# A change to a kernel

A Trainium2 kernel in raw Bass. Each change is traced through the code before it is run; then its result is given, and at the end why.

## The inputs

From the reference program:

~~~python
kernel_name = 'mk_macaron_d1_jaxref_r4_7463c1'
~~~

The reference program's inputs, by name, type and shape:

~~~text
L0_attn_x: float32 [4, 1024, 256]
L0_attn_Wq: float32 [256, 256]
L0_attn_bq: float32 [256]
L0_attn_Wk: float32 [256, 256]
L0_attn_bk: float32 [256]
L0_attn_Wv: float32 [256, 256]
L0_attn_bv: float32 [256]
L0_attn_Wo: float32 [256, 256]
L0_attn_bo: float32 [256]
L0_attn_J_attn: float32 [16, 16, 16]
L0_attn_lambda_attn: float32 []
L0_ffn_Wg: float32 [256, 8]
L0_ffn_W_in: float32 [8, 256, 1024]
L0_ffn_W_out: float32 [8, 512, 256]
~~~

## The kernel

This version passes the check below. Parts that the changes do not touch are left out, as marked.

~~~python
from contextlib import ExitStack
import concourse.bass as bass
from concourse import mybir
F32 = mybir.dt.float32
F32R = mybir.dt.float32r
BF16 = mybir.dt.bfloat16
I32 = mybir.dt.int32
ALU = mybir.AluOpType
ACT = mybir.ActivationFunctionType
AX = mybir.AxisListType
P = 128
BATCH, SEQ, D = 4, 1024, 256
TOK = BATCH * SEQ
NT = TOK // P
KD = D // P
EXP, TOPK, FF = 8, 2, 512
CAP = 1280
ST = CAP // P
# ... lines 19 to 21 left out
ROW = 264
LN_EPS = 1e-5
CHUNKS = [(0, 512), (512, 512), (1024, 256)]
class Kit:
# ... lines 26 to 33 left out
    def part(self, eng):
# ... lines 35 to 43 left out
    def sems_until(self, ctx, prefix, names):
        some = [ctx.enter_context(self.nc.semaphore(f"{prefix}_{n}")) for n in names.split()]
# ... lines 46 to 51 left out
    def sem(self, name):
        return self.ctx.enter_context(self.nc.semaphore(name))
# ... lines 54 to 67 left out
    link.done = 0
# ... lines 69 to 86 left out
        "stats": kit.sb("stats", [P, NT, 6]),
# ... lines 88 to 90 left out
HEADS, HD = 16, 16
GH = 4
NG = HEADS // GH
HP = 32
HV = HD + 1
PACK = 6 * HD
KT = SEQ // P
QC = 512
def tile_stats(nc, c, t):
    return nc.vector.bn_stats(c["stats"][:].rearrange("p t s -> p (t s)")[:, bass.ds(t * 6, 6)], c["x"][:, bass.ds(t * D, D)])
def load_x(kit, c, sp, x_dram):
    xv = x_dram.rearrange("(t p) d -> p t d", p=P)
    n = NT // 4
    for q in range(4):
        sp.dma_start(c["x"][:, q * n * D:(q + 1) * n * D].rearrange("p (t d) -> p t d", d=D),
                     xv[:, q * n:(q + 1) * n, :]).then_inc(c["x_in"][q], 16)
def clear_aside(c, sp, sum_dram):
    sp.wait_ge(c["blank_ready"], 1)
    for q in range(2):
        sp.dma_start(sum_dram[TOK + q * CAP // 2:TOK + (q + 1) * CAP // 2, :].rearrange("(p j) c -> p (j c)", p=P), c["blank"][:]).then_inc(c["zeroed"], 16)
def build_constants(kit, c, pool, link):
    nc = kit.nc
    nc.gpsimd.memset(c["blank"][:], 0.0).then_inc(c["blank_ready"], 1)
# ... lines 114 to 116 left out
    link(nc.gpsimd.affine_select(out=c["ident"][:], in_=c["ident"][:], compare_op=ALU.not_equal, fill=1.0,
                                 base=0, pattern=[[-1, P]], channel_multiplier=1))
    link(nc.gpsimd.affine_select(out=c["before_bf"][:], in_=c["before_bf"][:], compare_op=ALU.is_ge, fill=0.0,
                                 base=-1, pattern=[[1, P]], channel_multiplier=-1))
    link(nc.gpsimd.affine_select(out=c["mask"][:, QC - P:], in_=c["mask"][:, QC - P:], compare_op=ALU.is_ge,
                                 fill=MASKED, base=0, pattern=[[-1, P]], channel_multiplier=1))
    link(nc.gpsimd.iota(c["rank_i"][:], pattern=[[-1, EXP]], base=EXP, channel_multiplier=0))
    link(nc.gpsimd.tensor_copy(c["rank"][:], c["rank_i"][:]))
    link(nc.gpsimd.affine_select(out=c["before_tile"][:], in_=c["before_tile"][:], compare_op=ALU.is_ge, fill=0.0,
                                 base=-1, pattern=[[1, NK]], channel_multiplier=-1))
    link(nc.gpsimd.iota(c["spots_i"][:], pattern=[[1, P]], base=0, channel_multiplier=0))
    link(nc.gpsimd.tensor_copy(c["spots"][:], c["spots_i"][:]))
    link(nc.gpsimd.iota(c["lane_i"][:], pattern=[[0, 1]], base=0, channel_multiplier=1))
    link(nc.gpsimd.tensor_copy(c["lane"][:], c["lane_i"][:]))
# ... lines 131 to 137 stand in the diff
    link(nc.vector.tensor_scalar(mean, mean, 0.5, None, ALU.mult))
    link(nc.vector.tensor_tensor(a, me, mo, ALU.subtract))
    link(nc.vector.tensor_tensor(a, a, a, ALU.mult))
# ... lines 141 to 146 stand in the diff
    link(nc.vector.tensor_tensor(b, b, ve, ALU.mult))
    link(nc.vector.tensor_scalar(b, b, -0.5, 1.5, ALU.mult, ALU.add))
    link(nc.vector.tensor_tensor(rstd, a, b, ALU.mult))
NIN, NOUT = KD * 2 * FF, KF * D
W_PARTS = [(z * NIN // 2, (z + 1) * NIN // 2) for z in range(2)] + [(NIN, NIN + NOUT)]
def expert_weights(kit, ctx, r):
    sb = lambda n, dt=F32: kit.sb(f"e{r}_{n}", [P, NIN + NOUT], dt, ctx)
    whole = lambda n: kit.sb(f"e{r}_{n}", [P, SLOTS], I32, ctx)
    return {"raw": sb("w_raw"), "hi": [sb(f"w_hi{u}", F32R) for u in range(2)], "lo": [sb(f"w_lo{u}", F32R) for u in range(2)],
# ... lines 156 to 161 left out
def gather_slots(pool, held, xn_dram, e, j):
    at = e * ST + j
    pool.indirect_dma_start(held["slots"][e % 2][:, j * ROW:(j + 1) * ROW], None, xn_dram,
                            bass.IndirectOffsetOnAxis(ap=held["token"][:, at:at + 1], axis=0)).then_inc(held["slots_in"][e % 2][chunk_of(j)], 16)
# ... lines 166 to 171 left out
def route(kit, c, r, x_dram, wg_dram, w_in_dram, w_out_dram, xn_dram, sum_dram, held):
    nc, x, wg = kit.nc, c["x"], c["wg"]
    CH, G = 2, NT // 4
    U = NT // CH
    PIECES = 4
    N = NK // PIECES
    HALVES = [slice(0, U), slice(U, NT)] if r == 0 else [slice(0, NT)]
    with ExitStack() as ctx:
        sb = lambda n, s, dt=F32: kit.sb(f"r{r}_{n}", s, dt, ctx)
        ps = lambda n, s: kit.ps(f"r{r}_{n}", s, ctx)
        mean, rstd = sb("mean", [P, NT]), sb("rstd", [P, NT])
        tmp = [sb(f"tmp{i}", [P, NT]) for i in range(3)]
# ... lines 184 to 206 left out
        stats_done = kit.sem(f"r{r}_stats_done")
# ... lines 208 to 211 left out
        with nc.Block() as block:
# ... lines 213 to 239 left out
                for j in range(FIRST_TILES):
                    gather_slots(nc.gpsimd, held, xn_dram, 0, j)
            @block.vector
# ... lines 243 to 250 stand in the diff
                for part, tiles in enumerate(HALVES):
                    if r == 0:
                        for t in range(NT)[tiles]:
                            if t % (NT // 4) == 0:
                                dve.wait_ge(c["x_in"][t // (NT // 4)], 16)
                            tile_stats(nc, c, t).then_inc(stats_done, 1)
                        dve.wait_ge(stats_done, tiles.stop)
                    normalize(tiles, part)
                dve.wait_ge(c["made"], 1)
                def choose(i):
                    tiles = slice(i * U, (i + 1) * U)
# ... lines 262 to 278 left out
                    nc.vector.tensor_copy(hot_bf[:, :, tiles, :], hot[:, :, tiles, :]).then_inc(hot_ready, 1)
# ... lines 280 to 340 left out
            def _(act):
                if r == 0:
                    nc.scalar.dma_start(c["wg"][:], wg_dram.rearrange("(k p) e -> p k e", p=P)).then_inc(c["wg_in"], 16)
                def roots(part):
                    tiles = HALVES[part]
# ... lines 346 to 352 left out
                def taken(g):
                    act.wait_ge(lgT_done, g + 1)
                    if g >= 2:
                        act.wait_ge(logits_done, g - 1)
                    nc.scalar.copy(lgT[g % 2][:], lgT_ps[0:EXP, :]).then_inc(lgT_ready, 1)
# ... lines 358 to 448 left out
def experts(kit, c, r, w_in_dram, w_out_dram, xn_dram, sum_dram, held, out_dram):
    nc = kit.nc
    with ExitStack() as ctx:
        sb = lambda n, s, dt=F32: kit.sb(f"e{r}_{n}", s, dt, ctx)
        ps = lambda n, s: kit.ps(f"e{r}_{n}", s, ctx)
        w_raw, w_hi, w_lo = held["raw"], held["hi"], held["lo"]
# ... lines 455 to 466 left out
        o_ps = [ps(f"o{u}", [P, 512]) for u in range(2)]
# ... lines 468 to 485 left out
        with nc.Block() as block:
# ... lines 487 to 497 left out
            def _(pool):
                last_row = nc.gpsimd.to_reg(TOK + CAP - 1)
                def send(e, ci):
                    c0, n = CHUNKS[ci]
                    for j in range(c0 // P, (c0 + n) // P):
                        pool.wait_ge(res_ready, e * ST + j + 1 + RES0)
                        kit.part(pool)
                        at = e * ST + j
# ... lines 506 to 641 left out
            def _(pe):
                pe.sem_inc(s_lo_done, 1)
                pe.sem_inc(res_ready, RES0)
                def transposes(e, u, tile, ci):
# ... lines 646 to 648 left out
                    for j in range(n // P):
                        for k in range(KD):
                            at = (c0 // P + j) * ROW + k * P
# ... lines 652 to 706 left out
U_HALF = QC // P
FIRST_LATER = SEQ // QC
ALL_HALVES = BATCH * SEQ // QC
def projections(kit, ctx, w):
    sb = lambda n, s, dt=F32: kit.sb(f"q_{n}", s, dt, ctx)
    proj = {"w": w, "loads": 3 + 2 * KD + 2 + 1,
            "hi": sb("w_hi", [P, PROJ_W + KD * P], F32R), "lo": sb("w_lo", [P, PROJ_W + KD * P], F32R),
            "bias": sb("bias", [P, 3, KD]), "mean": sb("mean", [P, NT]), "rstd": sb("rstd", [P, NT]),
            "vals": sb("vals", [P, NG, U_HALF, GH, HV]),
            "tq_hi": sb("tq_hi", [P, QC], F32R), "tq_lo": sb("tq_lo", [P, QC], F32R),
            "bv": sb("bv", [P, D]), "lam": sb("lam", [P, 1])}
    proj["in"], proj["split"] = kit.sems("q", "w_in w_split")
    proj["x_in"] = kit.sems("q_x_in", "0 1 2 3")
    return proj
def wt(a, m, k, e0, n):
    return a[:, (m * KD + k) * D + e0:(m * KD + k) * D + e0 + n]
# ... lines 723 to 725 left out
HALF, OUTS = GH * HD, 2 * 16
# ... lines 727 to 739 left out
def load_projections(eng, proj):
    w, loaded = proj["w"], proj["in"]
# ... lines 742 to 751 left out
def load_group(eng, group, packs, v_dram, gi, sem):
    qp, kp, vg = group
    rows = packs.rearrange("n a (r j) c -> n (a r) (j c)", j=GH)[bass.ds(gi, 1), :, :]
    for t, to, at, n in ((qp, 0, 0, 4 * HD), (qp, 4 * HD, 0, 2 * HD), (kp, 0, 4 * HD, 2 * HD), (kp, 2 * HD, 4 * HD, 4 * HD)):
        eng.dma_start(t[to:to + n, :, :].rearrange("p j c -> p (j c)").bitcast(F32),
                      rows[:, at:at + n, :].rearrange("o p c -> (o p) c")).then_inc(sem, 16)
    eng.dma_start(vg[:].rearrange("p t h c -> p (t h c)"), v_dram[gi, :, :, :].rearrange("p t c -> p (t c)")).then_inc(sem, 16)
# ... lines 759 to 762 left out
def project(kit, c, passing, proj, sum_dram, packs, v_dram, group, group_in):
    nc, x = kit.nc, c["x"]
    U = QC // P
    with ExitStack() as ctx:
        sb = lambda n, s, dt=F32: kit.sb(f"q_{n}", s, dt, ctx)
        ps = lambda n, s: kit.ps(f"q_{n}", s, ctx)
        mean, rstd, vals, raw = proj["mean"], proj["rstd"], proj["vals"], proj["raw"]
        tmp = [sb(f"tmp{i}", [P, NT]) for i in range(3)]
        w_hi, w_lo, bias, bv, lam = (proj[n] for n in ("hi", "lo", "bias", "bv", "lam"))
        stage = [sb(f"stage{u}", [P, D]) for u in range(U)]
        x_hi, x_lo = ([sb(f"{n}{u}", [P, KD, QC], F32R) for u in range(2)] for n in ("x_hi", "x_lo"))
        full = {n: [sb(f"{n}{u}", [P, QC]) for u in range(KD)] for n in ("q", "tq", "t", "k", "tk")}
        tq_hi, tq_lo = ([proj[n], sb(f"{n}1", [P, QC], F32R)] for n in ("tq_hi", "tq_lo"))
# ... lines 776 to 779 left out
        v_ps = [ps(f"v{u}", [P, QC]) for u in range(2)]
        (stats_done, v_ready, root_ready, root_done, normed, tposed, x_hi_done, x_lo_done,
         y_done, full_done, hi_done, lo_done, tq_rest, t_done, t_read, v_done, v_read, v_out, pool_lo) = kit.sems_until(
# ... lines 783 to 788 stand in the diff
            @block.sync
            def _(sp):
                rows = lambda a: a.rearrange("p (t d) -> p t d", d=D)
                def reload(b):
                    sp.dma_start(rows(x[:])[:, b * BT:(b + 1) * BT, :],
                                 sum_dram[b * SEQ:(b + 1) * SEQ, :].rearrange("(t p) d -> p t d", p=P)).then_inc(proj["x_in"][b], 16)
                reload(0)
                load_projections(sp, proj)
                for b in range(1, BATCH):
                    reload(b)
                for sem, n in ((pool_lo, 6), (tq_rest, 2), (lo_done, 2), (t_read, 2), (full_done, 8), (v_out, 16)) + tuple((out, OUTS) for out in q_out + k_out):
                    sp.sem_inc(sem, n)
                for i in HALVES:
                    for g in range(KD):
                        sp.wait_ge(pool_lo, 6 + (i + 1) * 6 - (3 if g == 0 else 0))
                        send_pack(sp, packs, pack[g], i, g, slice(K_HI, 8), k_out[g])
                        sp.wait_ge(lo_done, 2 + (i + 1) * 2 - (1 if g == 0 else 0))
# ... lines 806 to 815 stand in the diff
                pool.wait_ge(v_ready, 1)
                nc.gpsimd.memset(vals[:, :, :, :, HD:HD + 1], 1.0).then_inc(v_ready, 1)
                pool.wait_ge(v_ready, 2)
                nc.gpsimd.memset(group[1][PACK:PACK + 1, :, :].bitcast(F32), 1.0).then_inc(v_ready, 1)
# ... lines 820 to 823 left out
                            pool.wait_ge(hi_done, i * 10 + g * 5 + (1, 3, 4)[n])
                            nc.gpsimd.tensor_tensor(pack[g][:, lo, :], full[name][g][:], pack[g][:, hi, :].bitcast(F32),
                                                    ALU.subtract).then_inc(pool_lo, 1)
# ... lines 827 to 840 stand in the diff
                    for u in range(U):
                        t = i * U + u
                        nc.vector.tensor_scalar(stage[u][:], x[:, bass.ds(t * D, D)],
                                                mean[:, bass.ds(t, 1)], rstd[:, bass.ds(t, 1)],
                                                ALU.subtract, ALU.mult).then_inc(normed, 1)
                def x_rest(i, half):
                    dve.wait_ge(x_hi_done, i + 1)
                    nc.vector.tensor_tensor(x_lo[half][:], tp[:], x_hi[half][:].bitcast(F32), ALU.subtract).then_inc(x_lo_done, 1)
                def splits(i, g):
                    for n, (name, to) in enumerate((("q", pack[g][:, Q_HI, :]), ("tq", tq_hi[g][:]),
                                                    ("k", pack[g][:, K_HI, :]), ("tk", pack[g][:, TK_HI, :]))):
                        dve.wait_ge(full_done, 8 + i * 8 + g * 4 + n + 1)
                        if name in "qk":
                            kit.part(dve)
                            dve.wait_ge((q_out if name == "q" else k_out)[g], OUTS + i * OUTS)
# ... lines 856 to 869 left out
                def body():
                    for half in range(2):
                        i = half
# ... lines 873 to 890 stand in the diff
                nc.vector.tensor_scalar(proj["bias"][:, 2, :], proj["bias"][:, 0, :], 0.25, None, ALU.mult).then_inc(proj["split"], 1)
# ... lines 892 to 898 stand in the diff
                    act.wait_ge(root_ready, done)
                    ts = slice(b0 * BT, b1 * BT)
                    nc.scalar.activation(rstd[:, ts], tmp[2][:, ts], ACT.Sqrt).then_inc(root_done, 1)
                def x_high(i, half):
                    act.wait_ge(tposed, i + 2)
                    nc.scalar.copy(x_hi[half][:], tp[:]).then_inc(x_hi_done, 1)
                def body():
                    for half in range(2):
                        i = half
                        for g in range(KD):
                            if g == 1 and i + 1 < FIRST_LATER:
                                x_high(i + 1, 1 - half)
                            for m in range(2):
                                n = g * 2 + m
                                names = (("q", "tq"), ("k", "tk"))[m]
                                act.wait_ge(y_done, i * 4 + n + 1)
# ... lines 915 to 925 left out
                act.wait_ge(proj["in"], proj["loads"] * 16)
# ... lines 927 to 931 left out
            def _(pe):
# ... lines 933 to 935 left out
                def split_product(out, terms, last_sem):
                    for z, (a, b) in enumerate(terms):
                        last = nc.tensor.matmul(out, a, b, start=(z == 0), stop=(z == len(terms) - 1))
                    last.then_inc(last_sem, 1)
# ... lines 940 to 959 left out
                def values(i, half, u):
                    pe.wait_ge(v_read, i * U + u + 1)
                    split_product(v_ps[u % 2][:, 0:D], [(a[half][:, k, u * P:(u + 1) * P], wt(b, 2, k, 0, D)) for k in range(KD)
                                                        for a, b in ((x_hi, w_hi), (x_lo, w_hi), (x_hi, w_lo))], v_done)
                def body():
                    for half in range(2):
                        i = half
                        go_on = i + 1 < FIRST_LATER
# ... lines 968 to 985 left out
def attend(kit, c, proj, sum_dram, packs, v_dram, o_dram, inv_dram, bo_dram, group, group_in):
    nc, x = kit.nc, c["x"]
    GROUPS = BATCH * NG
    NB = 3
# ... lines 990 to 996 left out
    NS = len(STEPS)
    UNITS = [(0, 0), (3, 0), (1, 0), (4, 0), (2, 0), (5, 0), (4, 1), (6, 0), (5, 1), (7, 0), (6, 1), (7, 1)]
    NU = len(UNITS)
    with ExitStack() as ctx:
        sb = lambda n, s, dt=F32: kit.sb(f"a_{n}", s, dt, ctx)
        ps = lambda n, s: kit.ps(f"a_{n}", s, ctx)
        tiles = [group] + [group_tiles(kit, ctx, u) for u in range(1, NB)]
# ... lines 1004 to 1007 left out
        neg = [c["stats"][:].rearrange("p t s -> p (t s)")[0:KT, 0:P].bitcast(F32R), sb("neg1", [KT, P], F32R)[:]]
        o_sb = [sb(f"o_sb{u}", [P, QC]) for u in range(2)]
        w_hi, w_lo, bias, bv, lam, vals, tq_hi, tq_lo = (proj[n] for n in ("hi", "lo", "bias", "bv", "lam", "vals", "tq_hi", "tq_lo"))
        x_hi, x_lo = (sb(n, [P, KD, QC], F32R) for n in ("x_hi", "x_lo"))
# ... lines 1012 to 1017 left out
        NM = 3
        m_ps = [ps(f"m{u}", [P, QC]) for u in range(NM)]
        o_ps = ps("o", [P, QC])
# ... lines 1021 to 1023 left out
        (normed, tposed, x_hi_done, x_rest, y_done, full_done, xh_in, high, low, t_done, t_full, v_done, v_read, v_out, q_out, k_out, blank) = kit.sems(
            "b", "normed tposed x_hi_done x_rest y_done full_done xh_in high low t_done t_full v_done v_read v_out q_out k_out blank")
        x_back = kit.sems("b_x_back", "0 1 2 3")
        loaded = [group_in] + kit.sems("a_loaded", "1 2")
# ... lines 1028 to 1033 left out
        SHARE = [2] * (NS * GH)
        Q, PER_GROUP, LEAD, LAG = NS * GH, GH * NU, NU, 4
        assert len(SHARE) == Q and sum(SHARE) == PER_GROUP
        EVENTS, after_units = [], [0]
        for k in range(GROUPS * PER_GROUP + LAG):
            if k < GROUPS * PER_GROUP:
# ... lines 1040 to 1042 left out
            after_units.append(len(EVENTS))
        def events(g, q):
            first = PER_GROUP * (g + 1) + LEAD + sum(SHARE[:q])
            at = lambda units: after_units[min(units, len(after_units) - 1)]
# ... lines 1047 to 1056 stand in the diff
            what = IN_GROUP[g % 2].get(q) if 0 <= g < HOSTS else None
            return [what[:1] + (half_in(g),) + what[1:]] if what else []
        def first_events():
            some = []
            for at, event in enumerate(EVENTS[:after_units[PER_GROUP + LEAD]]):
                some += [what[:1] + (FIRST_LATER,) + what[1:] for what in IN_FIRST.get(at, ())]
                some.append(event)
            return some
        ORDER = first_events()
        for g in range(GROUPS):
            for q in range(Q):
                ORDER += events(g, q) + project_at(g, q)
        def kind(event):
            return event[0] if type(event[0]) is str else "turn" if event[2] is None else "max"
        BANK, BEFORE, used = {}, {}, [(-NM, None)] * NM
        for at, event in enumerate(ORDER):
            u = min(range(NM), key=lambda z: used[z][0])
            BANK[event], BEFORE[event] = u, used[u][1]
            used[u] = (at + (4 if kind(event) in "xytv" else 0), event)
        def bank(event):
            return BANK[event]
        def nth(i, g=0):
            return (i - FIRST_LATER) * KD + g
        def groups(body):
            for g in range(GROUPS):
                body(g, g % NB)
        with nc.Block() as block:
            @block.sync
            def _(sp):
# ... lines 1086 to 1093 stand in the diff
                    sp.wait_ge(low, nth(i, g) * 5 + 4)
                    send_pack(sp, packs, pack, i, g, slice(K_HI, 8), k_out)
# ... lines 1096 to 1102 stand in the diff
                    load_half(sp, xh, sum_dram, i, xh_in)
                def all_out(i):
# ... lines 1105 to 1122 stand in the diff
                for q in range(4):
                    rows = slice(q * TOK // 4, (q + 1) * TOK // 4)
                    sp.dma_start(x[:, q * NT // 4 * D:(q + 1) * NT // 4 * D].rearrange("p (t d) -> p t d", d=D),
                                 sum_dram[rows, :].rearrange("(t p) d -> p t d", p=P)).then_inc(x_back[q], 16)
                for g in range(HOSTS, GROUPS - NB):
                    next_groups(g, g % NB)
                for ch in range(2):
                    sp.wait_ge(stored[ch], OUT0 + (GROUPS - NG) * 16)
                sp.dma_start(sums, of_heads(o_dram)[0:EARLY // 2, HD, :, :]).then_inc(sums_in, 16)
# ... lines 1132 to 1134 left out
                for ch in range(2):
                    sp.wait_ge(stored[ch], OUT0 + GROUPS * 16)
            @block.gpsimd
            def _(pool):
# ... lines 1139 to 1141 left out
                pool.sem_inc(made, 1)
                def split(i, g, some):
                    for z, (order, whole, hi, lo) in enumerate(some):
                        nc.gpsimd.tensor_copy(hi, whole).then_inc(high, 1)
                    for z, (order, whole, hi, lo) in enumerate(some):
                        pool.wait_ge(high, nth(i, g) * 5 + order + 1)
                        nc.gpsimd.tensor_tensor(lo, whole, hi.bitcast(F32), ALU.subtract).then_inc(low, 1)
                def queries(i, g):
                    if nth(i, g):
                        pool.wait_ge(q_out, nth(i, g) * OUTS)
                    pool.wait_ge(full_done, nth(i, g) * 4 + 2)
                    split(i, g, ((0, full[1], tq_hi[:], tq_lo[:]), (1, full[0], pack[:, Q_HI, :], pack[:, Q_LO, :])))
                def keys(i, g):
                    if nth(i, g):
                        pool.wait_ge(k_out, nth(i, g) * OUTS)
                    pool.wait_ge(full_done, nth(i, g) * 4 + 4)
                    split(i, g, ((2, full[2], pack[:, K_HI, :], pack[:, K_LO, :]), (3, full[3], pack[:, TK_HI, :], pack[:, TK_LO, :])))
                def tangents(i, g):
                    pool.wait_ge(t_full, nth(i, g) + 1)
                    split(i, g, ((4, full[1], pack[:, T_HI, :], pack[:, T_LO, :]),))
                def rest_of_half(i, g):
                    queries(i, g)
                    keys(i, g)
                    tangents(i, g)
                BO_FROM, BO_TILES = HOSTS + 1, NT // (GROUPS - HOSTS - 2) // 2
                xv = x[:].rearrange("p (t d) -> p t d", d=D)
                def add_bo(g, n):
                    t0 = ((g - BO_FROM) * 2 + n) * BO_TILES
                    if g == BO_FROM and n == 0:
                        pool.wait_ge(bo_in, 16)
                    pool.wait_ge(x_back[t0 // (NT // 4)], 16)
# ... lines 1173 to 1183 stand in the diff
                            if z == 0:
                                pool.wait_ge(weighed, 2 + g * NS * GH + (s + 1) * GH)
                                kit.part(pool)
                            block_w = wts[(u * NS + s) % 2][:, :, col:col + P]
                            nc.gpsimd.affine_select(out=block_w, in_=block_w, compare_op=ALU.is_ge, fill=0.0, base=0,
                                                    pattern=[[0, GH], [1, P]], channel_multiplier=-1).then_inc(cleared, 1)
                        if s == 1:
                            if g < HOSTS:
                                rest_of_half(half_in(g), g % 2)
                            elif BO_FROM <= g < GROUPS - 1:
                                for n in range(2):
                                    add_bo(g, n)
                groups(body)
# ... lines 1197 to 1203 stand in the diff
                        dve.wait_ge(xh_in, (i - FIRST_LATER) * 16)
                    for u in range(U_HALF):
                        t = i * U_HALF + u
# ... lines 1207 to 1228 stand in the diff
                    dve.wait_ge(maxed, m + 1)
                    width = (qt + 1) * P - part * QC if part or qt < 4 else QC
                    top, products = parts[h % 2][:, qt, part:part + 1], m_ps[at][:, 0:width]
                    if (qt + 1) * P == part * QC + width:
                        kit.part(dve)
                        nc.vector.tensor_tensor_reduce(products, products, c["mask"][:, QC - width:], 1.0, MASKED,
                                                       ALU.add, ALU.max, top).then_inc(max_read, 1)
                    else:
                        nc.vector.reduce_max(top, products, AX.X).then_inc(max_read, 1)
                    if z == NU - 1:
                        dve.wait_ge(max_read, m + 1)
# ... lines 1240 to 1255 stand in the diff
            def _(act):
                act.sem_inc(mixed, 2)
                def negate(n, h):
                    act.wait_ge(turned, n * GH + h + 1 + 2)
                    if h >= 2:
                        act.wait_ge(row_in[h - 2], (n + 1) * 16)
                    elif n:
                        act.wait_ge(row_in[h + 2], n * 16)
                    nc.scalar.activation(neg[h % 2], m_ps[bank((n, h, None))][0:KT, 0:P], ACT.Copy, scale=-1.0).then_inc(negated, 1)
                def row(n, h):
                    act.wait_ge(negated, n * GH + h + 1)
                    nc.scalar.dma_start(qp[n % NB][PACK:PACK + 1, h, :].bitcast(F32), neg[h % 2].bitcast(F32)).then_inc(row_in[h], 16)
                def take(g, ch):
                    act.wait_ge(mixed, 2 + g * NS + (2, 6)[ch])
                    act.wait_ge(stored[ch], OUT0 + g * 16)
                    nc.scalar.copy(o_sb[ch][:], o_ps[:]).then_inc(o_taken, 1)
# ... lines 1272 to 1275 left out
                def queries_or_keys(i, g, m, at):
                    act.wait_ge(y_done, nth(i, g) * 2 + m + 1)
                    if m == 0:
                        if nth(i, g):
                            act.wait_ge(low, nth(i, g) * 5)
                        nc.scalar.activation(full[0], m_ps[at][:], ACT.Identity, bias=bias[:, 2, g:g + 1], scale=0.25).then_inc(full_done, 1)
                    else:
                        nc.scalar.activation(full[2], m_ps[at][:], ACT.Identity, bias=bias[:, 1, g:g + 1]).then_inc(full_done, 1)
                    nc.scalar.activation(full[2 * m + 1], m_ps[at][:], ACT.Tanh, bias=bias[:, m, g:g + 1]).then_inc(full_done, 1)
                def tangents(i, g, at):
# ... lines 1286 to 1294 stand in the diff
                def body(g, u):
                    for s in range(NS):
                        for j in range(GH):
                            q = s * GH + j
                            act.wait_ge(scored, g * NS * GH + q + 1)
# ... lines 1300 to 1307 left out
                            for n, h, z in (events(g, q - 1) if q else events(g - 1, Q - 1) if g else []):
# ... lines 1309 to 1324 left out
            def _(pe):
                pe.sem_inc(weighed, 2)
                pe.sem_inc(o_taken, 1)
                def free_bank(event):
                    last = BEFORE[event]
                    if last is None:
                        return
                    what = kind(last)
                    if what == "turn":
                        pe.wait_ge(negated, last[0] * GH + last[1] + 1)
                    elif what == "max":
                        pe.wait_ge(max_read, last[0] * PER_GROUP + last[1] * NU + last[2] + 1)
                    elif what == "x":
                        pe.wait_ge(x_rest, nth(*last[1:]) + 1)
                    elif what == "y":
                        pe.wait_ge(full_done, nth(*last[1:3]) * 4 + last[3] * 2 + 2)
# ... lines 1341 to 1347 stand in the diff
                    return last
                def turn_x(i, k, at):
                    pe.wait_ge(normed, (i - FIRST_LATER + 1) * U_HALF)
                    for u in range(U_HALF):
                        last = nc.tensor.transpose(m_ps[at][:, u * P:(u + 1) * P], xh[:, u * D + k * P:u * D + (k + 1) * P], c["ident"][:])
                    last.then_inc(tposed, 1)
                def queries_or_keys(i, g, m, at):
                    if (g, m) == (0, 0):
                        pe.wait_ge(x_rest, nth(i + 1))
                    split_product(m_ps[at][:], [(wt(a, m, k, g * P, P), b[:, k, :]) for k in range(KD)
                                                for a, b in ((w_hi, x_hi), (w_hi, x_lo), (w_lo, x_hi))]).then_inc(y_done, 1)
# ... lines 1359 to 1371 stand in the diff
                def max_unit(n, h, z):
                    qt, part = UNITS[z]
                    if (h, z) == (0, 0):
                        pe.wait_ge(loaded[n % NB], (n // NB + 1) * NL * 16)
                    free_bank((n, h, z))
                    width = (qt + 1) * P - part * QC if part or qt < 4 else QC
                    stream = max(width, 2 * P)
                    nc.tensor.matmul(m_ps[bank((n, h, z))][:, 0:stream], qp[n % NB][0:PACK, h, qt * P:(qt + 1) * P],
                                     kp[n % NB][0:PACK, h, part * QC:part * QC + stream], start=True, stop=True).then_inc(maxed, 1)
                def turn(n, h):
                    pe.wait_ge(topped, n * GH + h + 1)
                    free_bank((n, h, None))
                    nc.tensor.transpose(m_ps[bank((n, h, None))][0:KT, 0:P], tops[h % 2][:], c["ident"][:]).then_inc(turned, 1)
# ... lines 1385 to 1392 left out
                def score(g, u, s, j):
# ... lines 1394 to 1397 left out
                    pe.wait_ge(weighed, g * NS * GH + q + 1)
                    for kt, col, q0, w, lead in blocks:
                        at = ch * QC + q0
# ... lines 1401 to 1403 left out
                def mix(g, u, s, blocks, done):
                    ch = STEPS[s][0]
                    for kt, col, q0, w, lead in blocks:
# ... lines 1407 to 1410 left out
                        for j in range(GH):
                            pe.wait_ge(weighed, 2 + g * NS * GH + s * GH + j + 1)
                            last = nc.tensor.matmul(o_ps[j * HP:j * HP + HV, q0:q0 + w], vg[u][:, kt, j, :],
                                                    wts[(u * NS + s) % 2][:, j, col:col + w], start=(kt == 0),
                                                    stop=(kt == ch * 4 + 2), skip_group_check=True)
# ... lines 1416 to 1421 stand in the diff
                            to_come = events(g, q)
                            ahead(to_come[:1])
                            score(g, u, s, j)
                            ahead(to_come[1:2])
                            if s:
                                blocks = STEPS[s - 1][1]
                                when = {1: (3,), 2: (1, 3), 3: (2, 3)}[len(blocks)]
                                part = {j_: blocks[n:n + 1] if n + 1 < len(when) else blocks[n:] for n, j_ in enumerate(when)}.get(j)
                                if part:
                                    mix(g, u, s - 1, part, j == 3)
                            ahead(to_come[2:])
# ... lines 1433 to 1439 stand in the diff
    nc, x = kit.nc, c["x"]
    U = QC // P
    with ExitStack() as ctx:
        wo = kit.sb("p_wo", [P, KD, D], F32, ctx)
        sums = kit.sb("p_sums", [P, QC], F32, ctx)
        o, inv, mean = ([kit.sb(f"p_{n}{u}", [P, KD, QC], F32, ctx) for u in range(2)] for n in ("o", "inv", "mean"))
        NY = U
        y_ps = [kit.ps(f"p_y{u}", [P, QC], ctx) for u in range(NY)]
        wo_in, sums_in, inverted, inv_out, averaged, y_done, y_read, stats_done = kit.sems(
            "p", "wo_in sums_in inverted inv_out averaged y_done y_read stats_done")
        o_in = kit.sems("p_o_in", "0 1")
        NL = KD * 2
        assert BATCH * HEADS * SEQ == P * QC
        with nc.Block() as block:
            @block.sync
            def _(sp):
                sp.dma_start(sums[EARLY:, :], of_heads(o_dram)[EARLY // 2:, HD, :, :]).then_inc(sums_in, 16)
# ... lines 1457 to 1460 left out
                def load(b, half):
                    sp.wait_ge(averaged, b * 2 + half + 1)
                    for k in range(KD):
                        heads = bass.ds(b * HEADS + k * HK, HK)
                        sp.dma_start(o[half][:, k, :], of_heads(o_dram)[heads, 0:HD, half, :]).then_inc(o_in[half], 16)
                        sp.dma_start(inv[half][:, k, :], inv_of[heads, half:half + 1, :]
                                     .to_broadcast([HK, HD, QC])).then_inc(o_in[half], 16)
# ... lines 1468 to 1477 left out
            def _(dve):
                dve.wait_ge(sums_in, 16)
                nc.vector.reciprocal(sums[EARLY:, :], sums[EARLY:, :]).then_inc(inverted, 1)
                with nc.vector.Fori(0, BATCH) as b:
                    def add(half):
# ... lines 1483 to 1518 left out
def program(nc, x, w, out):
    with ExitStack() as ctx:
        kit = Kit(nc, ctx)
        c = constants(kit)
        scratch = lambda name, shape: nc.dram_tensor(name, shape, F32, kind="Internal").ap()
        xn_dram = scratch("normalized", (TOK, ROW))
        sum_dram = scratch("sums", (TOK + CAP, D))
        packs = scratch("packs", (BATCH * NG, 8, GH * HD, SEQ))
        v_dram = scratch("values", (BATCH * NG, P, KT, GH * HV))
# ... lines 1528 to 1535 left out
            c["blank"] = kit.sb("blank", [P, ST // 2 * D], F32, first)
            for name, width in (("rank_i", EXP), ("spots_i", P), ("lane_i", 1), ("aside_i", SLOTS)):
                c[name] = kit.sb(name, [P, width], I32, first)
            c["x_in"] = kit.sems("const_x_in", "0 1 2 3")
            c["wg_in"], c["made"], c["blank_ready"], c["zeroed"] = kit.sems("const", "wg_in made blank_ready zeroed")
            mixture(0, None)
        with ExitStack() as passing:
            with ExitStack() as attention:
                group = group_tiles(kit, attention, 0)
                group_in = kit.sem("a_loaded_0")
                proj = projections(kit, attention, w)
# ... lines 1547 to 1578 left out
~~~

## The check

Each version is built for the chip and then run in the instruction-level simulator with its race detector on. The run must end, and the outputs must be finite and agree with the reference within bounds. A version can fail by a data race, a semaphore race, a deadlock, NaN or inf, wrong values, a read of memory that it has not written, or a refusal by the build. The simulator fills memory that was never written with NaN and refuses most reads of bytes that still belong to an earlier tile.

## Change 1, to the kernel above

~~~diff
--- before.py
+++ after.py
@@ -131,7 +131,7 @@
     link(nc.gpsimd.iota(c["aside_i"][:].rearrange("p (e j) -> p e j", e=EXP), pattern=[[0, EXP], [P, ST]], base=TOK + P, channel_multiplier=1))
     link(nc.gpsimd.tensor_copy(c["aside"][:], c["aside_i"][:]))
     pool.sem_inc(c["made"], 1)
-def rstd_of(nc, link, mean, rstd, stats, tmp, root_ready, act_ready, done=1):
+def variance_of(nc, link, mean, stats, tmp, root_ready):
     me, qe, mo, qo = stats[:, :, 1], stats[:, :, 2], stats[:, :, 4], stats[:, :, 5]
     a, b, ve = tmp
     link(nc.vector.tensor_tensor(mean, me, mo, ALU.add))
@@ -141,6 +141,8 @@
     link(nc.vector.tensor_tensor(b, qe, qo, ALU.add))
     link(nc.vector.tensor_scalar(b, b, 1.0 / D, LN_EPS, ALU.mult, ALU.add))
     nc.vector.scalar_tensor_tensor(ve, a, 0.25, b, ALU.mult, ALU.add).then_inc(root_ready, 1)
+def rstd_of(nc, link, rstd, tmp, act_ready, done=1):
+    a, b, ve = tmp
     nc.vector.wait_ge(act_ready, done)
     link(nc.vector.reciprocal(a, rstd))
     link(nc.vector.tensor_tensor(b, a, a, ALU.mult))
@@ -243,8 +245,9 @@
             def _(dve):
                 link = chain(kit, dve, "dve_step")
                 def normalize(tiles, part):
-                    rstd_of(nc, link, mean[:, tiles], rstd[:, tiles], c["stats"][:, tiles, :], [a[:, tiles] for a in tmp],
-                            root_ready, root_done, part + 1)
+                    some = [a[:, tiles] for a in tmp]
+                    variance_of(nc, link, mean[:, tiles], c["stats"][:, tiles, :], some, root_ready)
+                    rstd_of(nc, link, rstd[:, tiles], some, root_done, part + 1)
                     for t in range(NT)[tiles]:
                         nc.vector.tensor_scalar(xn[:, t * D:(t + 1) * D], x[:, t * D:(t + 1) * D], mean[:, t:t + 1],
                                                 rstd[:, t:t + 1], ALU.subtract, ALU.mult).then_inc(normed, 1)
@@ -783,6 +786,7 @@
             passing, "q", "stats_done v_ready root_ready root_done normed tposed x_hi_done x_lo_done "
             "y_done full_done hi_done lo_done tq_rest t_done t_read v_done v_read v_out pool_lo")
         q_out, k_out = kit.sems_until(passing, "q_q_out", "0 1"), kit.sems_until(passing, "q_k_out", "0 1")
+        proj["outs"] = [(out, OUTS + FIRST_LATER * OUTS) for out in q_out + k_out] + [(v_out, 16 + FIRST_LATER * NG * 16)]
         BT = NT // BATCH
         HALVES = range(FIRST_LATER)
         with nc.Block() as block:
@@ -806,10 +810,6 @@
                         send_pack(sp, packs, pack[g], i, g, slice(0, K_HI), q_out[g])
                     sp.wait_ge(v_read, (i + 1) * U + 2)
                     send_values(sp, v_dram, vals, i, v_out)
-                for out in q_out + k_out:
-                    sp.wait_ge(out, OUTS + FIRST_LATER * OUTS)
-                sp.wait_ge(v_out, 16 + FIRST_LATER * NG * 16)
-                load_group(nc.sync, group, packs, v_dram, 0, group_in)
             @block.gpsimd
             def _(pool):
                 nc.gpsimd.memset(vals[:], 0.0).then_inc(v_ready, 1)
@@ -827,14 +827,18 @@
             @block.vector
             def _(dve):
                 link = chain(kit, dve, "dve_step")
-                def statistics(b0, b1, done):
-                    for b in range(b0, b1):
-                        dve.wait_ge(proj["x_in"][b], 16)
-                        for t in range(b * BT, (b + 1) * BT):
-                            tile_stats(nc, c, t).then_inc(stats_done, 1)
+                tiles_of = lambda b0, b1: slice(b0 * BT, b1 * BT)
+                def statistics(b):
+                    dve.wait_ge(proj["x_in"][b], 16)
+                    for t in range(b * BT, (b + 1) * BT):
+                        tile_stats(nc, c, t).then_inc(stats_done, 1)
+                def variances(b0, b1):
+                    ts = tiles_of(b0, b1)
                     dve.wait_ge(stats_done, b1 * BT)
-                    ts = slice(b0 * BT, b1 * BT)
-                    rstd_of(nc, link, mean[:, ts], rstd[:, ts], c["stats"][:, ts, :], [a[:, ts] for a in tmp], root_ready, root_done, done)
+                    variance_of(nc, link, mean[:, ts], c["stats"][:, ts, :], [a[:, ts] for a in tmp], root_ready)
+                def deviations(b0, b1, done):
+                    ts = tiles_of(b0, b1)
+                    rstd_of(nc, link, rstd[:, ts], [a[:, ts] for a in tmp], root_done, done)
                 dve.sem_inc(tposed, 1)
                 def norm(i):
                     dve.wait_ge(tposed, i + 1)
@@ -873,18 +877,27 @@
                         go_on = i + 1 < FIRST_LATER
                         if go_on:
                             norm(i + 1)
+                            statistics(1)
                         splits(i, 0)
                         tangents(i, 0)
+                        if not go_on:
+                            variances(1, BATCH)
                         if go_on:
                             x_rest(i + 1, 1 - half)
                         splits(i, 1)
                         tangents(i, 1)
+                        if go_on:
+                            statistics(2)
                         dve.wait_ge(v_out, 16 + i * NG * 16)
                         for u in range(U):
                             dve.wait_ge(v_done, i * U + u + 1)
                             nc.vector.tensor_tensor(vals[:, :, u, :, 0:HD], v_ps[u % 2][:, 0:D].rearrange("p (g h c) -> p g h c", h=GH, c=HD),
                                                     bv[:].rearrange("p (g h c) -> p g h c", h=GH, c=HD), ALU.add).then_inc(v_read, 1)
-                statistics(0, 1, 1)
+                        if go_on:
+                            statistics(3)
+                statistics(0)
+                variances(0, 1)
+                deviations(0, 1, 1)
                 norm(0)
                 dve.wait_ge(proj["split"], 1)
                 nc.vector.tensor_tensor(proj["lo"][:], raw[:], proj["hi"][:].bitcast(F32), ALU.subtract).then_inc(proj["split"], 1)
@@ -892,7 +905,7 @@
                 x_rest(0, 0)
                 dve.wait_ge(v_ready, 2)
                 body()
-                statistics(1, BATCH, 2)
+                deviations(1, BATCH, 2)
             @block.scalar
             def _(act):
                 def roots(b0, b1, done):
@@ -1047,10 +1060,10 @@
             return EVENTS[at(first):at(first + SHARE[q])]
         LATER = range(FIRST_LATER, ALL_HALVES)
         HOSTS = 2 * (len(LATER) - 1)
-        IN_FIRST = {0: (("x", 0), ("x", 1), ("y", 0, 0), ("y", 0, 1), ("v", 0), ("v", 1)), 8: (("t", 0),),
-                    20: (("y", 1, 0), ("y", 1, 1)), 34: (("t", 1),)}
-        IN_GROUP = ({0: ("x", 0), 1: ("x", 1), 4: ("y", 0, 0), 6: ("y", 0, 1), 13: ("t", 0), 20: ("v", 0), 22: ("v", 1)},
-                    {4: ("y", 1, 0), 6: ("y", 1, 1), 13: ("t", 1)})
+        IN_FIRST = {0: (("x", 0), ("x", 1), ("y", 0, 0), ("y", 0, 1), ("v", 0), ("v", 1), ("v", 2), ("v", 3), ("t", 0)),
+                    8: (("y", 1, 0),), 12: (("y", 1, 1),), 40: (("t", 1),)}
+        IN_GROUP = ({0: ("x", 0), 3: ("x", 1), 5: ("y", 0, 0), 6: ("y", 0, 1), 13: ("t", 0), 18: ("v", 0), 21: ("v", 1), 23: ("v", 2)},
+                    {5: ("y", 1, 0), 6: ("y", 1, 1), 9: ("v", 3), 15: ("t", 1)})
         def half_in(g):
             return FIRST_LATER + 1 + g // 2
         def project_at(g, q):
@@ -1086,8 +1099,6 @@
                 def next_groups(g, u):
                     sp.wait_ge(mixed, MIX0 + (g + 1) * NS)
                     load_group(nc.sync, tiles[u], packs, v_dram, g + NB, loaded[u])
-                for g in range(1, NB):
-                    load_group(nc.sync, tiles[g], packs, v_dram, g, loaded[g])
                 for ch in range(2):
                     sp.sem_inc(stored[ch], OUT0)
                 def packs_out(i, g):
@@ -1096,7 +1107,7 @@
                     sp.wait_ge(low, nth(i, g) * 5 + 5)
                     send_pack(sp, packs, pack, i, g, slice(0, K_HI), q_out)
                 def values_out(i):
-                    sp.wait_ge(v_read, nth(i + 1))
+                    sp.wait_ge(v_read, (i + 1 - FIRST_LATER) * U_HALF)
                     send_values(sp, v_dram, vals, i, v_out)
                 def next_half(i):
                     sp.wait_ge(tposed, nth(i))
@@ -1105,18 +1116,24 @@
                     sp.wait_ge(q_out, nth(i + 1) * OUTS)
                     sp.wait_ge(k_out, nth(i + 1) * OUTS)
                     sp.wait_ge(v_out, (i + 1 - FIRST_LATER) * NG * 16)
+                for out, n in proj["outs"]:
+                    sp.wait_ge(out, n)
+                load_group(nc.sync, tiles[0], packs, v_dram, 0, loaded[0])
                 next_half(FIRST_LATER + 1)
+                packs_out(FIRST_LATER, 0)
+                load_group(nc.sync, tiles[1], packs, v_dram, 1, loaded[1])
                 values_out(FIRST_LATER)
-                packs_out(FIRST_LATER, 0)
+                load_group(nc.sync, tiles[2], packs, v_dram, 2, loaded[2])
                 packs_out(FIRST_LATER, 1)
                 for g in range(HOSTS):
                     i = half_in(g)
-                    packs_out(i, g % 2)
                     if g % 2 == 0:
+                        packs_out(i, 0)
                         if i + 1 in LATER:
                             next_half(i + 1)
+                    else:
                         values_out(i)
-                    else:
+                        packs_out(i, 1)
                         all_out(i)
                     next_groups(g, g % NB)
                 sp.dma_start(bo[:], bo_dram.partition_broadcast(P)).then_inc(bo_in, 16)
@@ -1173,11 +1190,11 @@
                     nc.gpsimd.tensor_tensor(xv[:, t0:t0 + BO_TILES, :], xv[:, t0:t0 + BO_TILES, :],
                                             bo[:].unsqueeze(1).to_broadcast([P, BO_TILES, D]), ALU.add).then_inc(bo_added, 1)
                 rest_of_half(FIRST_LATER, 0)
-                pool.wait_ge(low, nth(FIRST_LATER, 1) * 5)
+                rest_of_half(FIRST_LATER, 1)
+                pool.wait_ge(low, nth(FIRST_LATER + 1) * 5)
                 for u in range(1, NB):
                     link(nc.gpsimd.memset(kp[u][PACK:PACK + 1, :, :].bitcast(F32), 1.0))
                 pool.sem_inc(made, 1)
-                rest_of_half(FIRST_LATER, 1)
                 def body(g, u):
                     for s in range(NS):
                         for z, (kt, col, q0, w, lead) in enumerate(on_diagonal(s)):
@@ -1197,7 +1214,6 @@
             @block.vector
             def _(dve):
                 dve.wait_ge(made, 1)
-                nc.vector.memset(o_ps[:], 0.0).then_inc(blank, 1)
                 dve.sem_inc(turned, 2)
                 def norm(i):
                     if nth(i):
@@ -1207,22 +1223,17 @@
                         here = xh[:, u * D:(u + 1) * D]
                         nc.vector.tensor_scalar(here, here if nth(i) else x[:, t * D:(t + 1) * D], proj["mean"][:, t:t + 1],
                                                 proj["rstd"][:, t:t + 1], ALU.subtract, ALU.mult).then_inc(normed, 1)
-                def taken(i, k, at):
-                    if nth(i):
-                        dve.wait_ge(y_done, nth(i) * 2)
-                        dve.wait_ge(v_done, nth(i))
-                    dve.wait_ge(tposed, nth(i, k) + 1)
-                    nc.vector.tensor_copy(x_hi[:, k, :], m_ps[at][:]).then_inc(x_hi_done, 1)
+                def rest_of_x(i, k, at):
                     dve.wait_ge(x_hi_done, nth(i, k) + 1)
                     nc.vector.tensor_tensor(x_lo[:, k, :], m_ps[at][:], x_hi[:, k, :].bitcast(F32), ALU.subtract).then_inc(x_rest, 1)
-                def add_bias(i, w, at):
+                def add_bias(i, u, at):
                     if nth(i):
                         dve.wait_ge(v_out, (i - FIRST_LATER) * NG * 16)
-                    dve.wait_ge(v_done, nth(i, w) + 1)
-                    for v in range(2):
-                        last = nc.vector.tensor_tensor(vals[:, :, 2 * w + v, :, 0:HD], m_ps[at][:, v * D:(v + 1) * D].rearrange("p (g h c) -> p g h c", h=GH, c=HD),
-                                                       bv[:].rearrange("p (g h c) -> p g h c", h=GH, c=HD), ALU.add)
-                    last.then_inc(v_read, 1)
+                    else:
+                        dve.wait_ge(*proj["outs"][-1])
+                    dve.wait_ge(v_done, (i - FIRST_LATER) * U_HALF + u + 1)
+                    nc.vector.tensor_tensor(vals[:, :, u, :, 0:HD], m_ps[at][:, 0:D].rearrange("p (g h c) -> p g h c", h=GH, c=HD),
+                                            bv[:].rearrange("p (g h c) -> p g h c", h=GH, c=HD), ALU.add).then_inc(v_read, 1)
                 def seen(n, h, z, at):
                     qt, part = UNITS[z]
                     m = n * PER_GROUP + h * NU + z
@@ -1240,16 +1251,28 @@
                         dve.wait_ge(turned, n * GH + h + 1)
                         nc.vector.reduce_max(tops[h % 2][:], parts[h % 2][:], AX.X).then_inc(topped, 1)
                         dve.wait_ge(topped, n * GH + h + 1)
+                def step(some):
+                    for event in some:
+                        if kind(event) == "max":
+                            seen(*event, bank(event))
+                        elif kind(event) == "v":
+                            add_bias(*event[1:], bank(event))
+                        elif kind(event) == "t" and event[2] == KD - 1 and event[1] + 1 in LATER:
+                            norm(event[1] + 1)
+                def late(some):
+                    for event in some:
+                        if kind(event) == "x":
+                            rest_of_x(*event[1:], bank(event))
                 norm(FIRST_LATER)
-                for event in ORDER:
-                    if kind(event) == "max":
-                        seen(*event, bank(event))
-                    elif kind(event) == "x":
-                        taken(*event[1:], bank(event))
-                    elif kind(event) == "v":
-                        add_bias(*event[1:], bank(event))
-                    elif kind(event) == "t" and event[2] == KD - 1 and event[1] + 1 in LATER:
-                        norm(event[1] + 1)
+                nc.vector.memset(o_ps[:], 0.0).then_inc(blank, 1)
+                for event in first_events():
+                    step([event])
+                    late([event])
+                for g in range(GROUPS):
+                    for q in range(Q):
+                        step(events(g, q) + project_at(g, q))
+                        if q:
+                            late(project_at(g, q - 1))
                 dve.wait_ge(sums_in, 16)
                 nc.vector.reciprocal(sums, sums).then_inc(inverted, 1)
             @block.scalar
@@ -1286,9 +1309,17 @@
                     act.wait_ge(t_done, nth(i, g) + 1)
                     act.wait_ge(low, nth(i, g) * 5 + 2)
                     nc.scalar.activation(full[1], m_ps[at][:], ACT.Copy, scale=lam[:, 0:1]).then_inc(t_full, 1)
+                def high_of_x(i, k, at):
+                    if nth(i):
+                        act.wait_ge(y_done, nth(i) * 2)
+                        act.wait_ge(v_done, (i - FIRST_LATER) * U_HALF)
+                    act.wait_ge(tposed, nth(i, k) + 1)
+                    nc.scalar.copy(x_hi[:, k, :], m_ps[at][:]).then_inc(x_hi_done, 1)
                 def projected(some):
                     for event in some:
-                        if kind(event) == "y":
+                        if kind(event) == "x":
+                            high_of_x(*event[1:], bank(event))
+                        elif kind(event) == "y":
                             queries_or_keys(*event[1:], bank(event))
                         elif kind(event) == "t":
                             tangents(*event[1:], bank(event))
@@ -1341,7 +1372,7 @@
                     elif what == "t":
                         pe.wait_ge(t_full, nth(*last[1:]) + 1)
                     else:
-                        pe.wait_ge(v_read, nth(*last[1:]) + 1)
+                        pe.wait_ge(v_read, (last[1] - FIRST_LATER) * U_HALF + last[2] + 1)
                 def split_product(out, terms):
                     for z, (a, b) in enumerate(terms):
                         last = nc.tensor.matmul(out, a, b, start=(z == 0), stop=(z == len(terms) - 1))
@@ -1359,13 +1390,9 @@
                 def tangents(i, g, at):
                     pe.wait_ge(low, nth(i, g) * 5 + 1)
                     split_product(m_ps[at][:], [(jt(w_hi, g), tq_hi[:]), (jt(w_hi, g), tq_lo[:]), (jt(w_lo, g), tq_hi[:])]).then_inc(t_done, 1)
-                def values(i, w, at):
-                    for v in range(2):
-                        u = 2 * w + v
-                        last = split_product(m_ps[at][:, v * D:(v + 1) * D],
-                                             [(a[:, k, u * P:(u + 1) * P], wt(b, 2, k, 0, D)) for k in range(KD)
-                                              for a, b in ((x_hi, w_hi), (x_lo, w_hi), (x_hi, w_lo))])
-                    last.then_inc(v_done, 1)
+                def values(i, u, at):
+                    split_product(m_ps[at][:, 0:D], [(a[:, k, u * P:(u + 1) * P], wt(b, 2, k, 0, D)) for k in range(KD)
+                                                     for a, b in ((x_hi, w_hi), (x_lo, w_hi), (x_hi, w_lo))]).then_inc(v_done, 1)
                 def projected(event):
                     free_bank(event)
                     {"x": turn_x, "y": queries_or_keys, "t": tangents, "v": values}[event[0]](*event[1:], bank(event))
@@ -1416,6 +1443,8 @@
                     if done:
                         last.then_inc(mixed, 1)
                 def body(g, u):
+                    if g == 1:
+                        pe.wait_ge(made, 2)
                     for s in range(NS):
                         for j in range(GH):
                             q = s * GH + j
@@ -1433,7 +1462,6 @@
                             ahead(project_at(g, q))
                     mix(g, u, NS - 1, STEPS[NS - 1][1], True)
                 ahead(first_events())
-                pe.wait_ge(made, 2)
                 pe.wait_ge(blank, 1)
                 groups(body)
 def project_out(kit, c, o_dram, inv_dram, wo_dram):
~~~

### Trace

1. Hunks in order.
 - `rstd_of` splits into `variance_of` and `rstd_of`; `normalize` calls both.
 - `project`: adds `proj["outs"]`; SP drops its final waits and the group 0 load; DVE statistics spread through the body.
 - `attend` tables: `IN_FIRST` and `IN_GROUP` move, with values now one event per 128 tokens ("v" 0..3).
 - SP: waits `outs`, loads tiles 0, 1, 2 between pack stores, reorders hosts.
 - Pool: `rest_of_half(2,1)` precedes the `kp` memsets.
 - DVE: `o_ps` memset moves, `taken` becomes `rest_of_x`, `late` added.
 - ACT: gains `high_of_x`.
 - PE: new `values`, new `v_read` count, `made` wait moves to g == 1.

2. Constants. FIRST_LATER = 2, LATER = 2..7, HOSTS = 10, GROUPS = 16. PER_GROUP = 48 = 2·Q, so Q = 24 and NS = 6. `half_in(g)` = 3 + g//2 reaches 7 at g = 9. The largest q key, 23, is in range.

3. `variance_of` and `rstd_of`. At the first call in each place the instruction sequence is the old one. In `project`, `statistics(1)`, (2) and (3) write tiles 8..31 of `stats` and each waits its own `x_in`. `statistics(3)` ends half 0; `variances(1, BATCH)` in half 1 waits `stats_done` ≥ 32 = 4·8. It writes `tmp` slices 8..31, and nothing rewrites a, b or ve before `deviations` waits `root_done` ≥ 2. `norm(1)` reads only batch 0 tiles. Could the second root meet the wrong increment? `root_ready` reaches 2 only from that variance. Correct values, with no race.

4. Removed SP waits. `outs` holds 32 + 2·32 for each pack semaphore and 16 + 2·64 = 144 for `v_out`, the same numbers as before. The semaphores live in `passing`, which encloses `attention`. SP waits them all before `load_group(... tiles[0] ...)`, so the DRAM reads of `packs` and `v_dram` follow the stores.

5. Do buffers still being read by those stores get rewritten? `vals` is persistent; `add_bias` for i = 2 waits `proj["outs"][-1]`, which closes it. The project's `pack[g]` is allocated in left-out lines. The visible allocations before it are tmp 0.4, stage 4, x 16, full 20 and extra tq 4 KiB, about 44 KiB. Eight slots of 2 KiB for two packs would end near 76 KiB, if they follow directly.
 In `attend`, tiles 1 and 2 take about 34 KiB each, 68 KiB in all. Their writers are SP loads after `outs`, and the Pool memset of `kp[1..2]`. Pool reaches that memset after `queries(2,1)` waited `q_out` ≥ 32, from a store SP issued after `outs`, so it is ordered. `wts` is written only after scores, behind maxima that wait `loaded`. Early writers include `xh`, `x_hi`, `x_lo`, `full` and the new `pack`; their addresses depend on left-out lines, with `wts` likely below them. This stays an open risk, not a finding.

6. First events. ORDER starts x0, x1, y00, y01, v0, v1, v2, v3, t0. The keys give banks 0, 1, 2, 0, 1, 2, 0, 1, 2. PE waits: y00 needs `x_rest` ≥ 2; v0 needs `x_rest` ≥ 2; v1 `full_done` ≥ 2; v2 ≥ 4; v3 `v_read` ≥ 1; t0 `v_read` ≥ 2 and `low` ≥ 1. DVE runs `step` then `late` in the same order, and ACT supplies `x_hi_done`. `low` ≥ 1 comes from Pool after `full_done` ≥ 2. No wait points forward.

7. SP against this. `next_half(3)` waits `tposed` ≥ 2. `packs_out(2,0)` waits `low` 4 and 5, the latter through t0 and `t_full`. Then load 1, `values_out(2)` at `v_read` ≥ 4, load 2, and `packs_out(2,1)`, which needs t1 at position 40. Group 1's maxima begin at unit 48, after position 40, and load 1 was issued before that store. Pool's `queries(2,1)` waits `q_out` ≥ 32, which SP gives without needing t1. ACT's y10 waits `low` ≥ 5. The chain moves. The placement of ACT's calls is left out.

8. `made`. Does group 0 need the moved memsets? They touch only `kp[1]` and `kp[2]`, row 96. The maxima ahead read `[0:PACK]`, rows 0..95. `score` on those tiles starts at g = 1, behind `pe.wait_ge(made, 2)`; each memset passes through `link` before the increment. `blank` is still waited before `groups(body)`.

9. Trip g = 0 and 1, half 3. x0 at q 0, DVE rest at q 1; x1 at q 3, rest at q 4; y00 at q 5 waits `x_rest` ≥ 4. The +4 key keeps an x bank out of use for about six events, two or three trips of q, by which time DVE has run `late` one trip on. At q 1 and q 4 there is no projection event, so `step` ahead of `late` blocks on nothing but maxima whose banks are free. No x sits at q 23, so none is lost by `if q`.

10. `high_of_x(3, k)` waits `y_done` ≥ 4 and `v_done` ≥ 4, all reads of the old `x_hi` and `x_lo`. DVE's `x_lo` write follows through `x_hi_done`, so its lost waits are covered transitively. ACT finishes the bank before DVE reads it: no PSUM collision.

11. Values. Half 3: v0, v1, v2 at q 18, 21, 23 of g = 0 and v3 at q 9 of g = 1. `add_bias` waits `v_out` ≥ 64; `values_out(2)` came earlier. `values_out(3)` waits `v_read` ≥ 8. `free_bank` uses (i − 2)·4 + u + 1, matching one increment per u. The PE group has start on z = 0 and uses columns 0..255 of its bank.

12. Pool stalls in s == 1 until t: q 13 even, q 15 odd, formerly 13. Can PE need a later diagonal first? At q 12..15 PE mixes s = 2. Its blocks are left out, but steps 2 and 3 open chunk 1, whose kt = 0 must start the accumulation; the diagonal blocks kt 4..7 suit steps 4 and 5, and `stop` names kt 6. A diagonal in step 2 would close a cycle; the printed lines do not suggest one.

13. SP hosts. Even: `packs_out(i,0)`, `next_half(i+1)`, `next_groups`. Odd: values at q 9, `packs_out(i,1)` after q 15, `all_out`, `next_groups`. Group 4 is loaded after g = 1 and first used at g = 2, q 18. `norm(4)` at g = 1, q 15 waits `xh_in` ≥ 32, issued in g = 0. Last: half 7 ends in g = 9, and `next_groups(9)` loads group 12, the first of batch 3. All in order.

14. Weighing. Every traced count agrees. The riskiest new access is the rewrite of `vals` under the unfinished store, closed by `dve.wait_ge(*proj["outs"][-1])`. What remains is address reuse of the project's `pack` and the layout of STEPS, both left out. The forecast is a pass, with a race as the main alternative.

Verdict before the run: it passes the check (chance of passing: 77 in 100).

### Result

The version passed the check. It also gave the right result on a Trainium2 chip.

## Why change 1 passed

A near version failed with a data race:

~~~text
RaceCondition: Single-core race (core 0)
WRITE(q_vals) without proper synchronization with prior op READ(q_vals) that updates q_v_out to 96, but this WRITE only waited on q_v_out >= 80. The prior op is SDMA packets on HWDGE queue of SP (qSPDynamicHW) engines 0,1,2,3,4,5,6,7,8,9,10,11,12,13,14,15 (#66 on engine 0).
Prior Instruction I-4841 :  SP DMACopy wait:S[q_v_read]>=10 out=[dt.float32@values_set+272:[[544, 128], [1, 272]]] in=[dt.float32@q_vals_set:[[1088, 128], [1, 272]]] queue=qSPDynamicHW mode=Copy oob_is_err=True cce_op=AluOpType.bypass single_packet=False ant_dge_precooked=True  update:S[q_v_out]+=16
[cut]
~~~

From that version to this one:

~~~diff
--- before.py
+++ after.py
@@ -1230,4 +1230,6 @@
                     if nth(i):
                         dve.wait_ge(v_out, (i - FIRST_LATER) * NG * 16)
+                    else:
+                        dve.wait_ge(*proj["outs"][-1])
                     dve.wait_ge(v_done, (i - FIRST_LATER) * U_HALF + u + 1)
                     nc.vector.tensor_tensor(vals[:, :, u, :, 0:HD], m_ps[at][:, 0:D].rearrange("p (g h c) -> p g h c", h=GH, c=HD),
~~~

The easiest place to break is the first rewrite of `vals` in `attend`. Both phases use this one buffer. `project` stores it for half 1 by DMA, and the change drops SP's wait for that store before the phase ends. In `add_bias`, `nth(2)` is 0, so the branch that waits for the new `v_out` is not taken. The new branch `dve.wait_ge(*proj["outs"][-1])` waits for the old `v_out` to reach 16 + 2·64 = 144, which is its total.

The near version lacks only that branch, and its message shows the result. The store waited `q_v_read` >= 10, that is (1 + 1)·4 + 2, so it belongs to half 1. It takes `q_v_out` from 80 to 96, while the write had only the earlier wait of 16 + 1·64 = 80. SP's own wait on `proj["outs"]` orders SP's loads, not DVE. `v_done` and the free PSUM bank say nothing of an SBUF read by DMA.

The kernel before the change was protected by `sp.wait_ge(v_out, 16 + FIRST_LATER * NG * 16)`, likely together with the end of the block.

The deciding rule comes from the DMA skill page and the message: only the full completion count shows that a DMA has finished, and a compute engine that writes its source is safe once it is ordered behind that count.

The trace in hindsight. The forecast was right. Step 5 decided it, with step 4's total of 144, and step 14 named the same access and closing line. One statement in step 5 is false: "Their writers are SP loads after `outs`, and the Pool memset". ACT's `row` also writes `qp[n % NB][PACK:PACK + 1, h, :]`, which for group 1 lies in tile 1. That write follows the group's maxima and so its load.

The recounted semaphore values and banks in steps 6 to 11 and 13 hold. Step 5's addresses for `pack`, step 7's ACT call order and step 12's layout of `STEPS` rested on left-out lines. The pass settles in the simulator that none of them fails there, and the separate chip run gave the right result.

To carry over. When a phase's final DMA waits move into the next phase, find each engine that rewrites a source buffer shared by both phases, and check that this engine itself is ordered behind the old semaphore's full total, above all on the first trip, where the new semaphore has nothing to wait for.
